# A change to a kernel

A Trainium2 kernel in raw Bass. Each change is traced through the code before it is run; then its result is given, and at the end why.

## The inputs

The reference program's inputs, by name, type and shape:

~~~text
x: float32 [8192, 256]
adj: float32 [8192, 8192]
L0_gnn_W: float32 [256, 256]
L0_gnn_We: float32 [8, 1]
L0_gnn_be: float32 [8]
L0_gnn_a_src: float32 [8, 32]
L0_gnn_a_dst: float32 [8, 32]
L0_gnn_Wr: float32 [256, 256]
L0_gnn_br: float32 [256]
L0_ffn_W_fx: float32 [512, 256]
L0_ffn_b_fx: float32 [512]
L0_ffn_W_x: float32 [512, 256]
L0_ffn_b_x: float32 [512]
L0_ffn_W_slice: float32 [64, 64]
L0_ffn_b_slice: float32 [64]
L0_ffn_temperature: float32 [1, 8, 1, 1]
L0_ffn_hy_in_w: float32 [1168, 512]
L0_ffn_hy_conv_w: float32 [640, 3]
L0_ffn_hy_conv_b: float32 [640]
L0_ffn_hy_dt_bias: float32 [8]
L0_ffn_hy_A_log: float32 [8]
L0_ffn_hy_D: float32 [8]
L0_ffn_hy_fcD_w: float32 [8, 512]
L0_ffn_hy_norm_w: float32 [512]
L0_ffn_hy_out_w: float32 [512, 512]
L0_ffn_out_w: float32 [256, 512]
L0_ffn_out_b: float32 [256]
~~~

## The kernel

This version passes the check below. Parts that the changes do not touch are left out, as marked.

~~~python
from contextlib import ExitStack
import numpy as np
import concourse.bass as bass
from concourse import mybir
P = 128
H = 8
D = 32
C = 256
G = 64
S = H * G
NS = 64
KC = 3
ROW = C + H
NCH = 12
CAND = 8 * NCH
K = 24
GR = 4
GROUPS = K // GR
BY_VECTOR, BY_POOL, BY_SCALAR = (0, 1), (2, 3), (4, 5)
EPS = 1e-5
BIG = 1e30
NV_ABS = 7
NV_DA = 16
NV_CONV = 30
NV_ACT = 36
NV_DECAY = 40
NV_MIX = 50
NV_MS = 60
NV_Y = 64
NA_YT = 11
ALU = mybir.AluOpType
ACT = mybir.ActivationFunctionType
F32 = mybir.dt.float32
U32 = mybir.dt.uint32
I32 = mybir.dt.int32
AX = mybir.AxisListType
ds = bass.ds
class Steps:
    def __init__(self, eng, sem, gate=None):
        self.eng, self.sem, self.n, self.base, self.gate = eng, sem, 0, 0, gate
    def __call__(self, ins):
        self.n += 1
        ins.then_inc(self.sem, 1)
        self.eng.wait_ge(self.sem, self.base + self.n)
        if self.gate is not None:
            self.eng.sem_inc(self.gate, 1)
def wait(eng, sem, value):
    if isinstance(value, int) and value <= 0:
        return
    eng.wait_ge(sem, value)
def loop(eng, n, body):
    body(0)
    if n > 1:
        with eng.Fori(1, n) as i:
            body(i)
def pipeline(eng, n, body):
    for t in range(4):
        body(t, t, 0)
    if n > 8:
        with eng.Fori(1, n // 4 - 1) as i:
            for j in range(4):
                body(i * 4 + j, j, i)
    for t in range(n - 4, n + 1):
        body(t, t % 4, t // 4)
def has(t, n):
    return not isinstance(t, int) or 0 <= t < n
def flat(ap):
    return ap.rearrange("p a c -> p (a c)")
def chunk_bounds(n):
    return [n * c // NCH for c in range(NCH + 1)]
def build(nc, t):
    N = t["x"].shape[0]
    NT = N // P
    XQ = 8
    TQ = NT // XQ
    node_table = nc.dram_tensor("node_table", [N, ROW], F32, kind="Internal").ap()
    residual_rows = nc.dram_tensor("residual_rows", [N, C], F32, kind="Internal").ap()
    weights_t = nc.dram_tensor("slice_weights_t", [NT, P, S], F32, kind="Internal").ap()
    bounds = chunk_bounds(N)
    with ExitStack() as ctx:
        def sb(name, shape, dt=F32, c=ctx):
            return c.enter_context(nc.sbuf_tensor(name, shape, dt))
        def sem(name):
            return ctx.enter_context(nc.semaphore(name))
        def ps(name, shape, c):
            return c.enter_context(nc.psum_tensor(name, [P, 512], F32))[:, 0:shape[1]]
        x_sb = sb("x_sb", [P, NT, C])
        src_score = sb("src_score", [P, NT, H])
# ... lines 89 to 109 left out
        with ExitStack() as c1:
# ... lines 111 to 149 left out
            with nc.Block() as block:
                @block.sync
                def _(sp):
                    for dst, src in loads:
                        sp.dma_start(dst, src).then_inc(weights_in, 16)
                    xr = t["x"].rearrange("(t p) c -> p t c", p=P)
                    for q in range(XQ):
                        sp.dma_start(x_sb[:, q * TQ:(q + 1) * TQ, :], xr[:, q * TQ:(q + 1) * TQ, :]).then_inc(x_in[q], 16)
                    with sp.Fori(0, NT // 2) as i:
                        for u in range(2):
                            rows = sp.snap((i * 2 + u) * P)
                            sp.wait_ge(h_copied, (i * 2 + u) + 1)
                            sp.dma_start(node_table[ds(rows, P), :], row_out[:, u, :]).then_inc(row_stored[u], 16)
                    rr = residual_rows.rearrange("(t p) c -> p t c", p=P)
                    sp.wait_ge(r_added, NT)
                    for q in range(XQ):
                        sp.dma_start(rr[:, q * TQ:(q + 1) * TQ, :], x_sb[:, q * TQ:(q + 1) * TQ, :]).then_inc(residual_stored, 16)
                    for u in range(2):
                        sp.wait_ge(row_stored[u], 16 * (NT // 2))
                    sp.wait_ge(residual_stored, 16 * XQ)
                @block.tensor
                def _(pe):
                    pe.wait_ge(weights_in, 16 * len(loads))
                    for c in range(2):
                        for b in range(2):
# ... lines 175 to 181 left out
                    for c in range(2):
# ... lines 183 to 186 left out
                        mm.then_inc(prep_pe, 1)
                    def turn(tile, u):
                        pe.wait_ge(xn_done, tile + 1)
                        wait(pe, xt_copied, tile - 1)
                        for b in range(2):
                            mm = pe.transpose(p_t[u][:, b * P:(b + 1) * P], xn[:, u, b * P:(b + 1) * P], ident[:])
                        mm.then_inc(xt_done, 1)
                    def products(tile, u):
                        pe.wait_ge(xt_copied, tile + 1)
                        wait(pe, h_copied, tile - 1)
                        wait(pe, r_added, tile - 1)
                        for b in range(2):
                            mm = pe.matmul(p_h[u][:], xn_t[:, u, b * P:(b + 1) * P], w_cat[:, b, :],
# ... lines 200 to 205 left out
                    def pair(i):
                        for u in range(2):
                            turn(i * 2 + u + 1, 1 - u)
                            products(i * 2 + u, u)
# ... lines 210 to 215 left out
                def _(act):
                    act.wait_ge(var_done, 1)
                    nc.scalar.activation(rstd[:], var[:], ACT.Sqrt).then_inc(std_done, 1)
                    def copy_rows(tile, u):
                        wait(act, r_done, tile - 1)
                        act.wait_ge(xt_done, tile + 1)
                        nc.scalar.copy(xn_t[:, u, :], p_t[u][:]).then_inc(xt_copied, 1)
                    def copy_features(tile, u, i):
                        wait(act, row_stored[u], i * 16)
                        act.wait_ge(h_done, tile + 1)
                        nc.scalar.copy(row_out[:, u, :], p_h[u][:, 0:ROW]).then_inc(h_copied, 1)
                    def pair(i):
                        for u in range(2):
                            copy_rows(i * 2 + u + 1, 1 - u)
                            copy_features(i * 2 + u, u, i)
                    copy_rows(0, 0)
                    loop(act, NT // 2 - 1, pair)
                    copy_rows(NT - 1, 1)
                    copy_features(NT - 2, 0, NT // 2 - 1)
                    copy_features(NT - 1, 1, NT // 2 - 1)
                @block.vector
                def _(dve):
                    step = Steps(dve, prep_dve)
                    dve.wait_ge(weights_in, 16 * len(loads))
                    step(nc.vector.tensor_copy(bx_wide[:], bx[:].unsqueeze(2).broadcast_to([G, H, P])))
                    step(nc.vector.tensor_scalar(temp[:], temp[:], 1e-6, None, ALU.max))
# ... lines 242 to 246 left out
                    recip = sem("recip")
                    nc.vector.reciprocal(temp[:], temp[:]).then_inc(recip, 1)
                    dve.wait_ge(recip, 1)
                    for c in range(2):
# ... lines 251 to 258 left out
                    dve.wait_ge(std_done, 1)
                    nc.vector.reciprocal(rstd[:], rstd[:]).then_inc(rstd_done, 1)
                    dve.wait_ge(rstd_done, 1)
                    def normalise(tile, u):
                        wait(dve, xt_done, tile - 1)
                        nc.vector.tensor_scalar(xn[:, u, :], flat(x_sb[:, ds(tile, 1), :]),
                                                mean[:, ds(tile, 1)], rstd[:, ds(tile, 1)],
                                                ALU.subtract, ALU.mult).then_inc(xn_done, 1)
                    def residual(tile, u):
                        dve.wait_ge(h_copied, tile + 1)
# ... lines 269 to 272 left out
                        xt = flat(x_sb[:, ds(tile, 1), :])
                        nc.vector.tensor_tensor(xt, xt, p_r[u][:], ALU.add).then_inc(r_added, 1)
                    def pair(i):
                        normalise(i * 2 + 1, 1)
                        residual(i * 2, 0)
                        normalise(i * 2 + 2, 0)
                        residual(i * 2 + 1, 1)
# ... lines 280 to 285 left out
                def _(pool):
                    pool.wait_ge(weights_in, 16 * len(loads))
                    with pool.Fori(0, NT) as i:
                        pool.wait_ge(xn_done, i + 1)
                        xt = flat(x_sb[:, ds(i, 1), :])
                        nc.gpsimd.tensor_tensor(xt, xt, br[:], ALU.add).then_inc(br_added, 1)
        over = sb("over", [P, 2, NT])
        over_flag = sb("over_flag", [P, 1])
        over_int = sb("over_int", [P, 1], I32)
        with ExitStack() as c2:
            adj = sb("adj", [P, 2, N], c=c2)
            near = sb("near", [P, 2, K, ROW], c=c2)
            base = sb("base", [P, CAND], c=c2)
            we = sb("we", [P, H], c=c2)
            vals = sb("vals", [P, CAND], c=c2)
            where = sb("where", [P, CAND], U32, c=c2)
            keys = sb("keys", [P, 4, CAND], c=c2)
            key = sb("key", [P, 2, 4 * 8], c=c2)
            edge = sb("edge", [P, K], c=c2)
            column = sb("column", [P, 2, K], U32, c=c2)
            none = sb("none", [P, K], c=c2)
            picked = sb("picked", [P, K, CAND], c=c2)
            z = sb("z", [P, K, H], c=c2)
            edge_score = sb("edge_score", [P, 2, K, H], c=c2)
            gone = sb("gone", [P, 2, K], c=c2)
            w = sb("w", [P, 2, K, H], c=c2)
            stat = sb("stat", [P, 3, H], c=c2)
            p_o = [ps(f"p_o{u}", [P, C], c2) for u in range(2)]
            consts_in = sem("a_consts_in")
            adj_in = [sem(f"adj_in{u}") for u in range(2)]
            adj_read = sem("adj_read")
            columns_done = sem("columns_done")
            near_in = [sem(f"near_in{u}") for u in range(2)]
            z_done, w_done, w_normed = sem("z_done"), sem("w_done"), sem("w_normed")
            near_scaled_v, near_scaled_p, near_scaled_a = sem("near_scaled_v"), sem("near_scaled_p"), sem("near_scaled_a")
            summed, added = sem("summed"), sem("added")
            listed, soft = sem("listed"), sem("soft")
            cleared = sem("near_cleared")
            gate, pool_gate = sem("gate"), sem("pool_gate")
            flag_max, flag_all, flag_done = sem("flag_max"), sem("flag_all"), sem("flag_done")
            def scale_rows(eng, u, g):
                ks = slice(g * GR, (g + 1) * GR)
                rows = near[:, u, ks, 0:C].rearrange("p k (h d) -> p k h d", h=H)
                return eng.tensor_tensor(rows, rows, w[:, u, ks, :].unsqueeze(3).broadcast_to([P, GR, H, D]), ALU.mult)
            with nc.Block() as block:
                @block.sync
                def _(sp):
                    sp.dma_start(base[:], t["cand_base"]).then_inc(consts_in, 16)
                    sp.dma_start(we[:], t["We"]).then_inc(consts_in, 16)
                    def pair(i):
                        for u in range(2):
                            rows = (i * 2 + u) * P
                            rows = rows if isinstance(rows, int) else sp.snap(rows)
                            wait(sp, adj_read, i * 2 + u - 1)
                            sp.dma_start(adj[:, u, :], t["adj"][ds(rows, P), :]).then_inc(adj_in[u], 16)
                    loop(sp, NT // 2, pair)
                @block.vector
                def _(dve):
                    nc.vector.memset(near[:], 0.0).then_inc(cleared, 1)
                    list_step, soft_step = Steps(dve, listed, gate), Steps(dve, soft)
                    dve.wait_ge(consts_in, 32)
                    def list_edges(tile, u, i):
                        step = list_step
                        step.base, step.n = tile * 13, 0
                        dve.wait_ge(adj_in[u], (i + 1) * 16)
                        dve.sem_inc(gate, 1)
                        for c in range(NCH):
                            ins = nc.vector.max(vals[:, 8 * c:8 * c + 8], adj[:, u, bounds[c]:bounds[c + 1]])
                        step(ins)
                        for c in range(NCH):
                            ins = nc.vector.max_index(where[:, 8 * c:8 * c + 8], vals[:, 8 * c:8 * c + 8],
                                                      adj[:, u, bounds[c]:bounds[c + 1]])
                        ins.then_inc(adj_read, 1)
                        dve.wait_ge(adj_read, tile + 1)
                        step(nc.vector.tensor_tensor(keys[:, 3, :], where[:], base[:], ALU.add))
                        step(nc.vector.scalar_tensor_tensor(keys[:, 0, :], vals[:], 0.0, keys[:, 3, :], ALU.is_gt, ALU.mult))
                        for r in range(3):
                            step(nc.vector.max(key[:, u, 8 * r:8 * r + 8], keys[:, r, :]))
                            step(nc.vector.match_replace(keys[:, r + 1, :], key[:, u, 8 * r:8 * r + 8], keys[:, r, :], 0.0))
                        step(nc.vector.max(key[:, u, K:K + 8], keys[:, 3, :]))
                        nc.vector.tensor_reduce(over[:, 0, ds(tile, 1)], vals[:].rearrange("p (c e) -> p c e", e=8)[:, :, 7],
                                                AX.X, ALU.max)
                        nc.vector.tensor_copy(over[:, 1, ds(tile, 1)], key[:, u, K:K + 1])
                        step(nc.vector.tensor_scalar(none[:], key[:, u, 0:K], 0.0, 4.0 * N, ALU.is_equal, ALU.mult))
                        nc.vector.scalar_tensor_tensor(column[:, u, :], none[:], -1.0, key[:, u, 0:K],
                                                       ALU.add, ALU.add).then_inc(columns_done, 1)
                        for k in range(K):
                            ins = nc.vector.scalar_tensor_tensor(picked[:, k, :], keys[:, 0, :], key[:, u, k:k + 1], vals[:],
                                                                 ALU.is_equal, ALU.mult, accum_out=edge[:, k:k + 1])
                        step(ins)
                        nc.vector.tensor_scalar(gone[:, u, :], key[:, u, 0:K], 0.0, -BIG, ALU.is_equal, ALU.mult)
                        step(nc.vector.tensor_tensor(edge_score[:, u, :, :], edge[:].unsqueeze(2).broadcast_to([P, K, H]),
                                                     we[:].unsqueeze(1).broadcast_to([P, K, H]), ALU.mult))
                    def softmax(tile, u, i):
                        step = soft_step
                        step.base, step.n = tile * 7, 0
                        dve.wait_ge(near_in[u], (i + 1) * 16 * K)
                        step(nc.vector.tensor_tensor(z[:], near[:, u, :, C:ROW],
                                                     src_score[:, ds(tile, 1), :].broadcast_to([P, K, H]), ALU.add))
                        step(nc.vector.tensor_tensor(z[:], z[:], edge_score[:, u, :, :], ALU.add))
                        step(nc.vector.scalar_tensor_tensor(z[:], z[:], 0.2, z[:], ALU.mult, ALU.max))
                        step(nc.vector.tensor_tensor(z[:], z[:], gone[:, u, :].unsqueeze(2).broadcast_to([P, K, H]), ALU.add))
                        step(nc.vector.tensor_reduce(stat[:, 0, :], z[:].rearrange("p k h -> p h k"), AX.X, ALU.max))
                        nc.vector.tensor_tensor(z[:], z[:], stat[:, 0, :].unsqueeze(1).broadcast_to([P, K, H]),
                                                ALU.subtract).then_inc(z_done, 1)
                        dve.wait_ge(w_done, tile + 1)
                        step(nc.vector.tensor_reduce(stat[:, 1, :], w[:, u, :, :].rearrange("p k h -> p h k"), AX.X, ALU.add))
                        step(nc.vector.reciprocal(stat[:, 2, :], stat[:, 1, :]))
                        nc.vector.tensor_tensor(w[:, u, :, :], w[:, u, :, :], stat[:, 2, :].unsqueeze(1).broadcast_to([P, K, H]),
                                                ALU.mult).then_inc(w_normed, 1)
                        dve.wait_ge(w_normed, tile + 1)
                        for g in BY_VECTOR:
                            scale_rows(nc.vector, u, g).then_inc(near_scaled_v, 1)
                    def add(tile, u):
                        dve.wait_ge(summed, (tile + 1) * GROUPS)
                        xt = flat(x_sb[:, ds(tile, 1), :])
                        nc.vector.tensor_tensor(xt, xt, p_o[u][:], ALU.add).then_inc(added, 1)
                    list_edges(0, 0, 0)
                    list_edges(1, 1, 0)
                    softmax(0, 0, 0)
                    with dve.Fori(1, NT // 2) as i:
                        list_edges(i * 2, 0, i)
                        softmax(i * 2 - 1, 1, i - 1)
                        add(i * 2 - 2, 0)
                        list_edges(i * 2 + 1, 1, i)
                        softmax(i * 2, 0, i)
                        add(i * 2 - 1, 1)
                    softmax(NT - 1, 1, NT // 2 - 1)
                    add(NT - 2, 0)
                    add(NT - 1, 1)
                    nc.vector.tensor_reduce(over_flag[:], over[:].rearrange("p a t -> p (a t)"), AX.X, ALU.max).then_inc(flag_max, 1)
                    dve.wait_ge(flag_all, 1)
                    nc.vector.tensor_scalar(over_int[:], over_flag[:], 0.0, None, ALU.is_gt).then_inc(flag_done, 1)
                    dve.wait_ge(flag_done, 1)
                @block.scalar
                def _(act):
                    def pair(i):
                        for u in range(2):
                            tile = i * 2 + u
                            act.wait_ge(z_done, tile + 1)
                            wait(act, near_scaled_p, (tile - 1) * len(BY_POOL))
                            nc.scalar.activation(w[:, u, :, :], z[:], ACT.Exp).then_inc(w_done, 1)
                            act.wait_ge(w_normed, tile + 1)
                            for g in BY_SCALAR:
                                for k in range(g * GR, (g + 1) * GR):
                                    for h in range(H):
                                        part = near[:, u, k, h * D:(h + 1) * D]
                                        ins = nc.scalar.mul(part, part, w[:, u, k, h:h + 1])
                                ins.then_inc(near_scaled_a, 1)
                    loop(act, NT // 2, pair)
                @block.gpsimd
                def _(pool):
                    pool.wait_ge(cleared, 1)
                    def gather(tile, u):
                        pool.wait_ge(columns_done, tile + 1)
                        pool.sem_inc(pool_gate, 1)
                        for g in range(GROUPS):
                            if not isinstance(tile, int) or tile >= 2:
                                pool.wait_ge(summed, (tile - 2) * GROUPS + g + 1)
                                pool.sem_inc(pool_gate, 1)
                            for k in range(g * GR, (g + 1) * GR):
                                pool.indirect_dma_start(
                                    out=near[:, u, k, :], out_offset=None, in_=node_table,
                                    in_offset=bass.IndirectOffsetOnAxis(ap=column[:, u, k:k + 1], axis=0),
                                    bounds_check=N - 1, oob_is_err=False).then_inc(near_in[u], 16)
                    def scale(tile, u):
                        pool.wait_ge(w_normed, tile + 1)
                        for g in BY_POOL:
                            scale_rows(nc.gpsimd, u, g).then_inc(near_scaled_p, 1)
                    def pair(i):
                        gather(i * 2 + 1, 1)
                        scale(i * 2, 0)
                        gather(i * 2 + 2, 0)
                        scale(i * 2 + 1, 1)
                    gather(0, 0)
                    loop(pool, NT // 2 - 1, pair)
                    gather(NT - 1, 1)
                    scale(NT - 2, 0)
                    scale(NT - 1, 1)
                    pool.wait_ge(flag_max, 1)
                    nc.gpsimd.partition_all_reduce(over_flag[:], over_flag[:], P, bass.bass_isa.ReduceOp.max).then_inc(flag_all, 1)
                @block.tensor
                def _(pe):
                    def pair(i):
                        for u in range(2):
                            tile = i * 2 + u
                            wait(pe, added, tile - 1)
                            for groups, scaled in ((BY_VECTOR, near_scaled_v), (BY_POOL, near_scaled_p), (BY_SCALAR, near_scaled_a)):
                                for n, g in enumerate(groups):
                                    pe.wait_ge(scaled, tile * len(groups) + n + 1)
                                    for k in range(g * GR, (g + 1) * GR):
                                        mm = pe.matmul(p_o[u][:], ident[:], near[:, u, k, 0:C], start=k == 0, stop=k == K - 1)
                                    mm.then_inc(summed, 1)
                    loop(pe, NT // 2, pair)
        JB = 4 * P
        NJ = N // JB
        flag = nc.values_load(over_int[0:1, 0:1], min_val=0, max_val=1)
        with nc.If(flag > 0), ExitStack() as c3:
# ... lines 484 to 492 left out
            MAX, BLOCK_MAX, NEW_MAX, DROP, KEEP, SUM, BLOCK_SUM, INV = range(8)
# ... lines 494 to 499 left out
            BEGIN, BLOCK, END = 3, 24, 3
            TILE = BEGIN + NJ * BLOCK + END
            with nc.Block() as block:
                @block.sync
                def _(sp):
                    sp.dma_start(we[:], t["We"]).then_inc(base_in, 16)
                    rr = residual_rows.rearrange("(t p) c -> p t c", p=P)
                    sp.dma_start(x_sb[:], rr).then_inc(base_in, 16)
                    with sp.Fori(0, NT) as i:
                        with sp.Fori(0, NJ) as j:
                            row, col = sp.snap(i * P), sp.snap(j * JB)
                            sp.wait_ge(dv, i * TILE + BEGIN + j * BLOCK)
                            sp.sem_inc(d_gate, 1)
                            sp.dma_start(a[:], t["adj"][ds(row, P), ds(col, JB)]).then_inc(d_in, 16)
                            sp.dma_start(nodes[:], node_table[ds(col, JB), :].rearrange("(b p) c -> p b c", p=P)).then_inc(d_in, 16)
                @block.vector
                def _(dve):
# ... lines 517 to 519 left out
                    def last(ap, n):
                        return ap.unsqueeze(2).broadcast_to([P, ap.shape[1], n])
# ... lines 522 to 565 left out
                def _(act):
                    with act.Fori(0, NT) as i:
                        with act.Fori(0, NJ) as j:
                            block_at = i * NJ + j
                            act.wait_ge(dv, i * TILE + BEGIN + j * BLOCK + 18)
                            nc.scalar.activation(w[:], z[:], ACT.Exp).then_inc(da_, 1)
                            nc.scalar.activation(stat[:, KEEP, :], stat[:, DROP, :], ACT.Exp).then_inc(da_, 1)
                            for h in range(H):
                                act.wait_ge(dp, block_at * 17 + 8 + h + 1)
                                nc.scalar.copy(w_t[:, h, :, :].rearrange("p b i -> p (b i)"), p_x[h % 2][:]).then_inc(da_, 1)
                @block.tensor
                def _(pe):
                    with pe.Fori(0, NT) as i:
                        with pe.Fori(0, NJ) as j:
                            block_at = i * NJ + j
                            dve_at = i * TILE + BEGIN + j * BLOCK
                            for h in range(H):
                                pe.wait_ge(dv, dve_at + (1 if h < 2 else h + 1))
                                for b in range(4):
                                    mm = pe.matmul(p_d[h % 2][:, b * P:(b + 1) * P], dst_wide[:, b, h, :], ident[:],
                                                   start=True, stop=True)
                                mm.then_inc(dp, 1)
                            for h in range(H):
                                pe.wait_ge(da_, block_at * 10 + (2 if h < 2 else h + 1))
                                for b in range(4):
                                    mm = pe.transpose(p_x[h % 2][:, b * P:(b + 1) * P], w[:, h, b * P:(b + 1) * P], ident[:])
                                mm.then_inc(dp, 1)
                            pe.wait_ge(da_, block_at * 10 + 10)
                            for h in range(H):
                                for b in range(4):
                                    mm = pe.matmul(p_a[:, h * D:(h + 1) * D], w_t[:, h, b, :], nodes[:, b, h * D:(h + 1) * D],
                                                   start=b == 0, stop=b == 3)
                            mm.then_inc(dp, 1)
                @block.gpsimd
                def _(pool):
                    pool.wait_ge(base_in, 32)
# ... lines 602 to 622 left out
            def by_head(ap):
                return ap.rearrange("p (h g) -> p h g", h=H)
# ... lines 625 to 633 left out
                    def normalise(tile, j):
                        wait(dve, t1_done, tile - 3)
                        nc.vector.tensor_scalar(xn[:, j, :], flat(x_sb[:, ds(tile, 1), :]),
                                                mean[:, ds(tile, 1)], rstd[:, ds(tile, 1)],
                                                ALU.subtract, ALU.mult).then_inc(xn_done, 1)
# ... lines 639 to 672 left out
                def _(act):
                    act.wait_ge(b_var, 1)
                    nc.scalar.activation(rstd[:], var[:], ACT.Sqrt).then_inc(b_std, 1)
                    def copy_rows(tile, u):
                        act.wait_ge(xt_done, tile + 1)
                        wait(act, logit_done, tile - 1)
                        nc.scalar.copy(xn_t[:, u, :], p_t[u][:]).then_inc(xt_copied, 1)
                    def exponentials(tile, u):
                        wait(act, sw_done, tile - 1)
                        act.wait_ge(shifted, tile + 1)
                        nc.scalar.activation(ex[:, u, :], logit[:, u, :], ACT.Exp).then_inc(ex_done, 1)
                    def copy_weights(tile, u, i):
                        wait(act, swt_stored[u], i * 16)
                        act.wait_ge(swt_done, tile + 1)
                        nc.scalar.copy(sw_t[:, u, :], p_s[u][:]).then_inc(swt_copied, 1)
                    copy_rows(0, 0)
                    copy_rows(1, 1)
                    def body(t, j, i):
                        if has(t, NT):
                            exponentials(t, j % 2)
                        if has(t - 1, NT):
                            copy_weights(t - 1, (j - 1) % 2, i * 2 + (j - 1) // 2)
                        if has(t + 2, NT):
                            copy_rows(t + 2, j % 2)
                    pipeline(act, NT, body)
                    act.wait_ge(t1_done, NT)
                    nc.scalar.copy(t1[:, 1, :], p_1[1][:]).then_inc(t1_copied, 1)
                @block.tensor
                def _(pe):
                    def turn(tile, u, j):
                        pe.wait_ge(xn_done, tile + 1)
                        wait(pe, xt_copied, tile - 1)
                        for b in range(2):
                            mm = pe.transpose(p_t[u][:, b * P:(b + 1) * P], xn[:, j, b * P:(b + 1) * P], ident[:])
                        mm.then_inc(xt_done, 1)
                    def logits(tile, u):
                        pe.wait_ge(xt_copied, tile + 1)
                        wait(pe, shifted, tile - 1)
                        for b in range(2):
                            mm = pe.matmul(p_l[u][:], xn_t[:, u, b * P:(b + 1) * P], wct[:, b, :], start=b == 0, stop=b == 1)
                        mm.then_inc(logit_done, 1)
# ... lines 714 to 735 left out
                def _(pool):
                    pool.wait_ge(sw_done, 1)
                    nc.gpsimd.tensor_copy(slice_sum[:], sw[:, 0, :]).then_inc(sum_done, 1)
                    def add(tile, u):
                        pool.wait_ge(sw_done, tile + 1)
                        pool.wait_ge(sum_done, tile)
                        nc.gpsimd.tensor_tensor(slice_sum[:], slice_sum[:], sw[:, u, :], ALU.add).then_inc(sum_done, 1)
                    add(1, 1)
                    with pool.Fori(1, NT // 2) as i:
                        for u in range(2):
                            add(i * 2 + u, u)
                @block.sync
                def _(sp):
                    def pair(i):
                        for u in range(2):
                            tile = i * 2 + u
                            if not isinstance(tile, int):
                                tile = sp.snap(tile)
                            sp.wait_ge(swt_copied, tile + 1)
                            sp.dma_start(weights_t[ds(tile, 1), :, :].rearrange("a p s -> p (a s)"), sw_t[:, u, :]).then_inc(swt_stored[u], 16)
                    loop(sp, NT // 2, pair)
                    for u in range(2):
                        sp.wait_ge(swt_stored[u], 16 * (NT // 2))
        L = G
        z_out = sb("z_out", [P, 4, C])
        with ExitStack() as c5:
            def w5(name, shape):
                return sb(name, shape, c=c5)
            IN = 2 * S + 2 * NS + 2 * H
# ... lines 765 to 807 left out
                def _(sp):
                    for dst, src in loads5:
                        sp.dma_start(dst, src).then_inc(h_in, 16)
# ... lines 811 to 877 left out
                def _(act):
                    step = Steps(act, ha)
                    act.wait_ge(h_in, 16 * len(loads5))
                    act.wait_ge(hp, 1)
                    step(nc.scalar.copy(sum_row[:], bank[1][0:1, :]))
                    act.wait_ge(hp, 3)
                    step(nc.scalar.copy(u_t[:].rearrange("p b l -> p (b l)"), bank[3][:, 0:4 * L]))
                    step(nc.scalar.activation(a_log[:], a_log[:], ACT.Exp))
                    act.wait_ge(hv, NV_ABS)
                    step(nc.scalar.activation(dt_exp[:], dt_abs[:], ACT.Exp, scale=-1.0))
                    act.wait_ge(hv, NV_ABS + 1)
                    step(nc.scalar.activation(dt_log[:], dt_one[:], ACT.Ln))
                    act.wait_ge(hv, NV_CONV)
                    nc.scalar.activation(tap_x[:], conv_x[:], ACT.Exp, scale=-1.0)
                    step(nc.scalar.activation(tap_bc[:], conv_bc[:], ACT.Exp, scale=-1.0))
                    step(nc.scalar.activation(gate[:], bank[4][0:L, :], ACT.Exp, scale=-1.0))
                    act.wait_ge(hp, 6)
                    step(nc.scalar.copy(x_row[:], bank[6][0:L, :]))
                    act.wait_ge(hv, NV_DECAY)
                    step(nc.scalar.activation(decay[:], decay[:], ACT.Exp))
                    act.wait_ge(hv, NV_MS)
                    step(nc.scalar.activation(ms[:, 2:3], ms[:, 1:2], ACT.Sqrt))
                    act.wait_ge(hp, 8)
                    step(nc.scalar.copy(y_t[:].rearrange("p b l -> p (b l)"), bank[3][:, 0:4 * L]))
                    act.wait_ge(hp, 10)
                    for q in range(2):
                        step(nc.scalar.copy(z_out[:, 2 * q:2 * q + 2, :].rearrange("p a c -> p (a c)"), bank[1 + q][:]))
# ... lines 905 to 1002 left out
                def _(sp):
                    sp.dma_start(out_b[:], t["out_b"]).then_inc(ob_in, 16)
                    def four(i):
                        for u in range(4):
                            tile = i * 4 + u
                            at = tile if isinstance(tile, int) else sp.snap(tile)
                            wait(sp, y_done, i * 4 + u - 3)
                            sp.dma_start(wt[:, u, :], weights_t[ds(at, 1), :, :].rearrange("a p s -> p (a s)")).then_inc(wt_in[u], 16)
                    loop(sp, NT // 4, four)
                @block.tensor
                def _(pe):
                    pe.wait_ge(ob_in, 16)
                    def four(i):
                        for u in range(4):
                            tile = i * 4 + u
                            pe.wait_ge(wt_in[u], (i + 1) * 16)
                            wait(pe, y_added, tile - 1)
                            for q in range(4):
                                pe.matmul(p_y[u % 2][:], wt[:, u, q * P:(q + 1) * P], z_out[:, q, :], start=q == 0, stop=False)
                            pe.matmul(p_y[u % 2][:], ones[0:1, :], out_b[:], start=False, stop=True).then_inc(y_done, 1)
                    loop(pe, NT // 4, four)
                @block.vector
                def _(dve):
                    def pair(i):
                        for u in range(2):
                            tile = i * 2 + u
                            wait(dve, y_stored[u], i * 16)
                            dve.wait_ge(y_done, tile + 1)
                            nc.vector.tensor_tensor(ob[:, u, :], flat(x_sb[:, ds(tile, 1), :]), p_y[u][:],
                                                    ALU.add).then_inc(y_added, 1)
                    loop(dve, NT // 2, pair)
                @block.scalar
                def _(act):
                    def pair(i):
                        for u in range(2):
                            tile = i * 2 + u
                            rows = tile * P
                            rows = rows if isinstance(rows, int) else act.snap(rows)
                            act.wait_ge(y_added, tile + 1)
                            act.dma_start(t["out"][ds(rows, P), :], ob[:, u, :]).then_inc(y_stored[u], 16)
                    loop(act, NT // 2, pair)
                    for u in range(2):
                        act.wait_ge(y_stored[u], 16 * (NT // 2))
def pick(inputs):
    g = {k: np.asarray(v) for k, v in inputs.items()}
    n = g["x"].shape[0]
    def rows(v, m=P):
        return np.broadcast_to(v.reshape(1, -1), (m, v.size))
    a_bd = np.zeros((H * D, 2 * H), g["x"].dtype)
    for h in range(H):
        a_bd[h * D:(h + 1) * D, h] = g["L0_gnn_a_dst"][h]
        a_bd[h * D:(h + 1) * D, H + h] = g["L0_gnn_a_src"][h]
    f = "L0_ffn_"
    b = chunk_bounds(n)
    t = {
        "x": g["x"], "adj": g["adj"],
        "ident": np.eye(P, dtype=np.float32), "ones": np.ones((P, P), np.float32),
        "cand_base": rows(np.repeat(np.asarray(b[:-1], np.float32) + 1, 8)),
        "upto": np.triu(np.ones((G, G), np.float32)), "onward": np.tril(np.ones((G, G), np.float32)),
        "W": g["L0_gnn_W"], "W_t": g["L0_gnn_W"].T, "Wr_t": g["L0_gnn_Wr"].T, "a_bd": a_bd,
        "br": rows(g["L0_gnn_br"]), "be": rows(g["L0_gnn_be"]), "We": rows(g["L0_gnn_We"]),
        "W_x": g[f + "W_x"], "W_slice_t": g[f + "W_slice"].T, "b_x_t": g[f + "b_x"].reshape(H, G).T,
        "b_slice": rows(g[f + "b_slice"]), "temp": rows(g[f + "temperature"]),
        "W_fx_t": g[f + "W_fx"].T, "b_fx": g[f + "b_fx"].reshape(1, S),
        "hy_in_t": g[f + "hy_in_w"].T, "hy_out_t": g[f + "hy_out_w"].T, "out_w_t": g[f + "out_w"].T,
        "fcD_t": g[f + "hy_fcD_w"].T, "conv_w": g[f + "hy_conv_w"], "conv_b_x": g[f + "hy_conv_b"][:S].reshape(4, P).T,
        "conv_b_bc": g[f + "hy_conv_b"][S:].reshape(2, NS).T,
        "dt_bias": rows(np.concatenate([g[f + "hy_dt_bias"]] * 2), G), "A_log": rows(g[f + "hy_A_log"], G),
        "hy_D": rows(g[f + "hy_D"], G), "norm_w": rows(g[f + "hy_norm_w"], G), "out_b": g[f + "out_b"].reshape(1, C),
    }
    return {k: np.ascontiguousarray(v) for k, v in t.items()}
def kernel(**inputs):
# ... lines 1075 to 1078 left out
    t = {k: nc.dram_tensor(f"in_{k}", v.shape, mybir.dt.from_np(v.dtype), kind="ExternalInput").ap() for k, v in arrays.items()}
    t["out"] = nc.dram_tensor("out", arrays["x"].shape, F32, kind="ExternalOutput").ap()
# ... lines 1081 to 1084 left out
~~~

## The check

Each version is built for the chip and then run in the instruction-level simulator with its race detector on. The run must end, and the outputs must be finite and agree with the reference within bounds. A version can fail by a data race, a semaphore race, a deadlock, NaN or inf, wrong values, a read of memory that it has not written, or a refusal by the build. The simulator fills memory that was never written with NaN and refuses most reads of bytes that still belong to an earlier tile.

## Change 1, to the kernel above

~~~diff
--- before.py
+++ after.py
@@ -44,6 +44,20 @@
         self.eng.wait_ge(self.sem, self.base + self.n)
         if self.gate is not None:
             self.eng.sem_inc(self.gate, 1)
+class Chain:
+    def __init__(self, eng, sem, gate):
+        self.eng, self.sem, self.gate, self.base, self.n = eng, sem, gate, 0, 0
+    def at(self, base, n):
+        self.base, self.n = base, n
+        return self
+    def after_last(self):
+        if not isinstance(self.base, int) or self.base + self.n > 0:
+            self.eng.wait_ge(self.sem, self.base + self.n)
+            self.eng.sem_inc(self.gate, 1)
+        return self
+    def step(self, ins):
+        self.n += 1
+        return ins.then_inc(self.sem, 1)
 def wait(eng, sem, value):
     if isinstance(value, int) and value <= 0:
         return
@@ -297,8 +311,8 @@
             near = sb("near", [P, 2, K, ROW], c=c2)
             base = sb("base", [P, CAND], c=c2)
             we = sb("we", [P, H], c=c2)
-            vals = sb("vals", [P, CAND], c=c2)
-            where = sb("where", [P, CAND], U32, c=c2)
+            vals = sb("vals", [P, 2, CAND], c=c2)
+            where = sb("where", [P, 2, CAND], U32, c=c2)
             keys = sb("keys", [P, 4, CAND], c=c2)
             key = sb("key", [P, 2, 4 * 8], c=c2)
             edge = sb("edge", [P, K], c=c2)
@@ -306,7 +320,7 @@
             none = sb("none", [P, K], c=c2)
             picked = sb("picked", [P, K, CAND], c=c2)
             z = sb("z", [P, K, H], c=c2)
-            edge_score = sb("edge_score", [P, 2, K, H], c=c2)
+            edge_score = sb("edge_score", [P, K, H], c=c2)
             gone = sb("gone", [P, 2, K], c=c2)
             w = sb("w", [P, 2, K, H], c=c2)
             stat = sb("stat", [P, 3, H], c=c2)
@@ -316,10 +330,10 @@
             adj_read = sem("adj_read")
             columns_done = sem("columns_done")
             near_in = [sem(f"near_in{u}") for u in range(2)]
-            z_done, w_done, w_normed = sem("z_done"), sem("w_done"), sem("w_normed")
+            w_done, w_normed = sem("w_done"), sem("w_normed")
             near_scaled_v, near_scaled_p, near_scaled_a = sem("near_scaled_v"), sem("near_scaled_p"), sem("near_scaled_a")
             summed, added = sem("summed"), sem("added")
-            listed, soft = sem("listed"), sem("soft")
+            maxed, listed, picked_all, soft = sem("maxed"), sem("listed"), sem("picked_all"), sem("soft")
             cleared = sem("near_cleared")
             gate, pool_gate = sem("gate"), sem("pool_gate")
             flag_max, flag_all, flag_done = sem("flag_max"), sem("flag_all"), sem("flag_done")
@@ -342,77 +356,127 @@
                 @block.vector
                 def _(dve):
                     nc.vector.memset(near[:], 0.0).then_inc(cleared, 1)
-                    list_step, soft_step = Steps(dve, listed, gate), Steps(dve, soft)
+                    listing, softening = Chain(dve, listed, gate), Chain(dve, soft, gate)
                     dve.wait_ge(consts_in, 32)
-                    def list_edges(tile, u, i):
-                        step = list_step
-                        step.base, step.n = tile * 13, 0
-                        dve.wait_ge(adj_in[u], (i + 1) * 16)
-                        dve.sem_inc(gate, 1)
-                        for c in range(NCH):
-                            ins = nc.vector.max(vals[:, 8 * c:8 * c + 8], adj[:, u, bounds[c]:bounds[c + 1]])
-                        step(ins)
-                        for c in range(NCH):
-                            ins = nc.vector.max_index(where[:, 8 * c:8 * c + 8], vals[:, 8 * c:8 * c + 8],
-                                                      adj[:, u, bounds[c]:bounds[c + 1]])
-                        ins.then_inc(adj_read, 1)
-                        dve.wait_ge(adj_read, tile + 1)
-                        step(nc.vector.tensor_tensor(keys[:, 3, :], where[:], base[:], ALU.add))
-                        step(nc.vector.scalar_tensor_tensor(keys[:, 0, :], vals[:], 0.0, keys[:, 3, :], ALU.is_gt, ALU.mult))
-                        for r in range(3):
-                            step(nc.vector.max(key[:, u, 8 * r:8 * r + 8], keys[:, r, :]))
-                            step(nc.vector.match_replace(keys[:, r + 1, :], key[:, u, 8 * r:8 * r + 8], keys[:, r, :], 0.0))
-                        step(nc.vector.max(key[:, u, K:K + 8], keys[:, 3, :]))
-                        nc.vector.tensor_reduce(over[:, 0, ds(tile, 1)], vals[:].rearrange("p (c e) -> p c e", e=8)[:, :, 7],
-                                                AX.X, ALU.max)
-                        nc.vector.tensor_copy(over[:, 1, ds(tile, 1)], key[:, u, K:K + 1])
-                        step(nc.vector.tensor_scalar(none[:], key[:, u, 0:K], 0.0, 4.0 * N, ALU.is_equal, ALU.mult))
-                        nc.vector.scalar_tensor_tensor(column[:, u, :], none[:], -1.0, key[:, u, 0:K],
-                                                       ALU.add, ALU.add).then_inc(columns_done, 1)
-                        for k in range(K):
-                            ins = nc.vector.scalar_tensor_tensor(picked[:, k, :], keys[:, 0, :], key[:, u, k:k + 1], vals[:],
-                                                                 ALU.is_equal, ALU.mult, accum_out=edge[:, k:k + 1])
-                        step(ins)
-                        nc.vector.tensor_scalar(gone[:, u, :], key[:, u, 0:K], 0.0, -BIG, ALU.is_equal, ALU.mult)
-                        step(nc.vector.tensor_tensor(edge_score[:, u, :, :], edge[:].unsqueeze(2).broadcast_to([P, K, H]),
-                                                     we[:].unsqueeze(1).broadcast_to([P, K, H]), ALU.mult))
-                    def softmax(tile, u, i):
-                        step = soft_step
-                        step.base, step.n = tile * 7, 0
-                        dve.wait_ge(near_in[u], (i + 1) * 16 * K)
-                        step(nc.vector.tensor_tensor(z[:], near[:, u, :, C:ROW],
-                                                     src_score[:, ds(tile, 1), :].broadcast_to([P, K, H]), ALU.add))
-                        step(nc.vector.tensor_tensor(z[:], z[:], edge_score[:, u, :, :], ALU.add))
-                        step(nc.vector.scalar_tensor_tensor(z[:], z[:], 0.2, z[:], ALU.mult, ALU.max))
-                        step(nc.vector.tensor_tensor(z[:], z[:], gone[:, u, :].unsqueeze(2).broadcast_to([P, K, H]), ALU.add))
-                        step(nc.vector.tensor_reduce(stat[:, 0, :], z[:].rearrange("p k h -> p h k"), AX.X, ALU.max))
-                        nc.vector.tensor_tensor(z[:], z[:], stat[:, 0, :].unsqueeze(1).broadcast_to([P, K, H]),
-                                                ALU.subtract).then_inc(z_done, 1)
-                        dve.wait_ge(w_done, tile + 1)
-                        step(nc.vector.tensor_reduce(stat[:, 1, :], w[:, u, :, :].rearrange("p k h -> p h k"), AX.X, ALU.add))
-                        step(nc.vector.reciprocal(stat[:, 2, :], stat[:, 1, :]))
-                        nc.vector.tensor_tensor(w[:, u, :, :], w[:, u, :, :], stat[:, 2, :].unsqueeze(1).broadcast_to([P, K, H]),
-                                                ALU.mult).then_inc(w_normed, 1)
-                        dve.wait_ge(w_normed, tile + 1)
-                        for g in BY_VECTOR:
-                            scale_rows(nc.vector, u, g).then_inc(near_scaled_v, 1)
+                    v = nc.vector
+                    LIST, SOFT = 10, 9
+                    def largest(tile, u, i, c):
+                        if c == 0:
+                            dve.wait_ge(adj_in[u], (i + 1) * 16)
+                            wait(dve, picked_all, tile - 1)
+                            dve.sem_inc(gate, 1)
+                        ins = v.max(vals[:, u, 8 * c:8 * c + 8], adj[:, u, bounds[c]:bounds[c + 1]])
+                        if c == NCH - 1:
+                            ins.then_inc(maxed, 1)
+                    def locate(tile, u, c):
+                        if c == 0:
+                            dve.wait_ge(maxed, tile + 1)
+                            dve.sem_inc(gate, 1)
+                        at = slice(8 * c, 8 * c + 8)
+                        ins = v.max_index(where[:, u, at], vals[:, u, at], adj[:, u, bounds[c]:bounds[c + 1]])
+                        if c == NCH - 1:
+                            ins.then_inc(adj_read, 1)
+                    def compact(tile, u, n):
+                        chain = listing.at(tile * LIST, n)
+                        if n == 0:
+                            dve.wait_ge(adj_read, tile + 1)
+                            chain.step(v.tensor_tensor(keys[:, 3, :], where[:, u, :], base[:], ALU.add))
+                        elif n == 1:
+                            chain.after_last().step(v.scalar_tensor_tensor(keys[:, 0, :], vals[:, u, :], 0.0, keys[:, 3, :],
+                                                                           ALU.is_gt, ALU.mult))
+                        elif n < 8:
+                            r = (n - 2) // 2
+                            at = slice(8 * r, 8 * r + 8)
+                            chain.after_last()
+                            if n % 2 == 0:
+                                chain.step(v.max(key[:, u, at], keys[:, r, :]))
+                            else:
+                                chain.step(v.match_replace(keys[:, r + 1, :], key[:, u, at], keys[:, r, :], 0.0))
+                        elif n == 8:
+                            chain.after_last().step(v.max(key[:, u, K:K + 8], keys[:, 3, :]))
+                            chain.step(v.tensor_scalar(none[:], key[:, u, 0:K], 0.0, 4.0 * N, ALU.is_equal, ALU.mult))
+                        elif n == 9:
+                            chain.at(tile * LIST, LIST).after_last()
+                            v.scalar_tensor_tensor(column[:, u, :], none[:], -1.0, key[:, u, 0:K],
+                                                   ALU.add, ALU.add).then_inc(columns_done, 1)
+                        elif n == 10:
+                            v.tensor_reduce(over[:, 0, ds(tile, 1)], vals[:, u, :].rearrange("p (c e) -> p c e", e=8)[:, :, 7],
+                                            AX.X, ALU.max)
+                            v.tensor_copy(over[:, 1, ds(tile, 1)], key[:, u, K:K + 1])
+                            v.tensor_scalar(gone[:, u, :], key[:, u, 0:K], 0.0, -BIG, ALU.is_equal, ALU.mult)
+                    def pick(tile, u, k):
+                        ins = v.scalar_tensor_tensor(picked[:, k, :], keys[:, 0, :], key[:, u, k:k + 1], vals[:, u, :],
+                                                     ALU.is_equal, ALU.mult, accum_out=edge[:, k:k + 1])
+                        if k == K - 1:
+                            ins.then_inc(picked_all, 1)
+                    def soften(tile, u, i, n):
+                        chain = softening.at(tile * SOFT, n)
+                        if n == 0:
+                            dve.wait_ge(picked_all, tile + 1)
+                            chain.step(v.tensor_tensor(edge_score[:], edge[:].unsqueeze(2).broadcast_to([P, K, H]),
+                                                       we[:].unsqueeze(1).broadcast_to([P, K, H]), ALU.mult))
+                        elif n == 1:
+                            dve.wait_ge(near_in[u], (i + 1) * 16 * K)
+                            chain.step(v.tensor_tensor(z[:], near[:, u, :, C:ROW],
+                                                       src_score[:, ds(tile, 1), :].broadcast_to([P, K, H]), ALU.add))
+                        elif n == 2:
+                            chain.after_last().step(v.tensor_tensor(z[:], z[:], edge_score[:], ALU.add))
+                        elif n == 3:
+                            chain.after_last().step(v.scalar_tensor_tensor(z[:], z[:], 0.2, z[:], ALU.mult, ALU.max))
+                        elif n == 4:
+                            chain.after_last().step(v.tensor_tensor(z[:], z[:], gone[:, u, :].unsqueeze(2).broadcast_to([P, K, H]),
+                                                                    ALU.add))
+                        elif n == 5:
+                            chain.after_last().step(v.tensor_reduce(stat[:, 0, :], z[:].rearrange("p k h -> p h k"), AX.X, ALU.max))
+                        elif n == 6:
+                            chain.after_last()
+                            chain.step(v.tensor_tensor(z[:], z[:], stat[:, 0, :].unsqueeze(1).broadcast_to([P, K, H]),
+                                                       ALU.subtract))
+                        elif n == 7:
+                            dve.wait_ge(w_done, tile + 1)
+                            chain.step(v.tensor_reduce(stat[:, 1, :], w[:, u, :, :].rearrange("p k h -> p h k"), AX.X, ALU.add))
+                        elif n == 8:
+                            chain.after_last().step(v.reciprocal(stat[:, 2, :], stat[:, 1, :]))
+                        elif n == 9:
+                            chain.after_last()
+                            v.tensor_tensor(w[:, u, :, :], w[:, u, :, :], stat[:, 2, :].unsqueeze(1).broadcast_to([P, K, H]),
+                                            ALU.mult).then_inc(w_normed, 1)
+                        elif n - 10 < len(BY_VECTOR):
+                            if n == 10:
+                                dve.wait_ge(w_normed, tile + 1)
+                            scale_rows(v, u, BY_VECTOR[n - 10]).then_inc(near_scaled_v, 1)
                     def add(tile, u):
                         dve.wait_ge(summed, (tile + 1) * GROUPS)
                         xt = flat(x_sb[:, ds(tile, 1), :])
-                        nc.vector.tensor_tensor(xt, xt, p_o[u][:], ALU.add).then_inc(added, 1)
-                    list_edges(0, 0, 0)
-                    list_edges(1, 1, 0)
-                    softmax(0, 0, 0)
-                    with dve.Fori(1, NT // 2) as i:
-                        list_edges(i * 2, 0, i)
-                        softmax(i * 2 - 1, 1, i - 1)
-                        add(i * 2 - 2, 0)
-                        list_edges(i * 2 + 1, 1, i)
-                        softmax(i * 2, 0, i)
-                        add(i * 2 - 1, 1)
-                    softmax(NT - 1, 1, NT // 2 - 1)
-                    add(NT - 2, 0)
-                    add(NT - 1, 1)
+                        v.tensor_tensor(xt, xt, p_o[u][:], ALU.add).then_inc(added, 1)
+                    def turn(t, u, i):
+                        for c in range(NCH):
+                            if has(t, NT):
+                                largest(t, u, i, c)
+                            if has(t - 1, NT):
+                                compact(t - 1, 1 - u, c)
+                            if has(t - 2, NT) and c == 0:
+                                soften(t - 2, u, i - 1, 0)
+                            if has(t - 3, NT) and c == 2:
+                                add(t - 3, 1 - u)
+                        for c in range(NCH):
+                            if has(t, NT):
+                                locate(t, u, c)
+                            if has(t - 1, NT):
+                                if c == 0:
+                                    dve.wait_ge(columns_done, t)
+                                    wait(dve, soft, (t - 2) * SOFT + 1)
+                                for k in range(c * K // NCH, (c + 1) * K // NCH):
+                                    pick(t - 1, 1 - u, k)
+                            if has(t - 2, NT):
+                                soften(t - 2, u, i - 1, c + 1)
+                    for t in range(4):
+                        turn(t, t % 2, t // 2)
+                    with dve.Fori(2, NT // 2) as i:
+                        for u in range(2):
+                            turn(i * 2 + u, u, i)
+                    for t in range(NT, NT + 3):
+                        turn(t, t % 2, t // 2)
                     nc.vector.tensor_reduce(over_flag[:], over[:].rearrange("p a t -> p (a t)"), AX.X, ALU.max).then_inc(flag_max, 1)
                     dve.wait_ge(flag_all, 1)
                     nc.vector.tensor_scalar(over_int[:], over_flag[:], 0.0, None, ALU.is_gt).then_inc(flag_done, 1)
@@ -422,7 +486,7 @@
                     def pair(i):
                         for u in range(2):
                             tile = i * 2 + u
-                            act.wait_ge(z_done, tile + 1)
+                            act.wait_ge(soft, tile * 9 + 7)
                             wait(act, near_scaled_p, (tile - 1) * len(BY_POOL))
                             nc.scalar.activation(w[:, u, :, :], z[:], ACT.Exp).then_inc(w_done, 1)
                             act.wait_ge(w_normed, tile + 1)
~~~

### Trace

1. The hunks, in order.
- New class `Chain`: sets a base and a count, waits for the sum, increments a gate, attaches one increment per step.
- `vals` and `where` become `[P, 2, CAND]`, indexed by `u`.
- `edge_score` becomes `[P, K, H]`, single.
- `z_done` goes; `maxed` and `picked_all` are added.
- The vector block: `list_edges` and `softmax` become `largest`, `locate`, `compact`, `pick`, `soften`, interleaved by `turn(t, u, i)` over four tiles in flight. `soft` now counts 9 a tile and `listed` 10.
- The scalar block waits on `soft` at `tile * 9 + 7` instead of on `z_done`.

2. Space and names. CAND is 96, so `vals` and `where` each grow by 384 bytes per partition; `edge_score` shrinks by 24·8·4 = 768. The net is zero. `for t in range(4)` makes `t` local to the vector function; nothing in that function indexes the dict `t[...]`. The local `pick` hides the module's `pick` only inside it. Operands are still of the old dtypes, with the same operations.

3. Does `listed` really advance by 10? In `compact`, n = 0 and n = 1 give one each, n = 2 to 7 give six, n = 8 gives two (`key[:, u, K:K + 8]` and `none`). That is 10. The waits: n = 1 needs base+1, n = 7 needs base+7, n = 8 needs base+8, and n = 9 calls `chain.at(tile * LIST, LIST)`, so base+10. For tile 0 these are 1..8 and 10; for tile 5, 51..58 and 60. Each consumer waits for its producer: `match_replace` at n = 3 waits for the `max` at n = 2. Then n = 10 reads `key[:, u, K:K+1]` after the base+10 wait. n = 11 does nothing.

4. Does `soft` advance by 9? n = 0 to 6 give seven, n = 7 and 8 one each. n = 2 waits for base+2, which covers both `edge_score` and the first `z`. n = 6 is the seventh, so the scalar engine's `tile * 9 + 7` means that the subtracted `z` is ready: 7 for tile 0, 16 for tile 1. The eighth increment follows `dve.wait_ge(w_done, tile + 1)`. n = 8 waits for base+8, n = 9 for base+9. n runs 1..12 in the second loop; 10 and 11 scale groups 0 and 1, and 12 falls through, since 2 is not below 2. All increments come from one FIFO engine, so no foreign increment can meet a wait.

5. First turns by hand. t = 0: `largest(0)`, `locate(0)`, where `locate` waits `maxed` ≥ 1. t = 1: `largest(1)` into slot 1, `compact(0, 0)` waits `adj_read` ≥ 1; then `pick(0)` waits `columns_done` ≥ 1, and `wait(dve, soft, -8)` returns. t = 2: `largest(2)` waits `picked_all` ≥ 1; `compact(1, 1)`, `soften(0, 0, 0, ·)`, `pick(1)` waits `soft` ≥ 1. t = 3 adds `add(0, 0)`, with `summed` ≥ 6. The picks divide as 2 per c, 24 in all.

6. Can `vals[:, u]` be overwritten too soon? `largest(t)` writes the slot of t-2. Its readers are `compact(t-2)` and `pick(t-2)`, and `wait(dve, picked_all, tile - 1)` means that picks through t-2 are complete. The FIFO order puts the `compact` readers before those picks. `where[:, u]` has its reader at n = 0 of `compact(t-2)`, already waited for by n = 1. Closed.

7. `keys[:, 0]` is single. `compact(t-1)` writes it at n = 1, while `pick(t-2)` reads it in the turn before. For t < NT the wait in `largest` at c = 0 covers it. At t = NT `largest` is skipped; does the wait vanish? `soften(NT-2, ..., 0)` at c = 0 does `dve.wait_ge(picked_all, tile + 1)`, which is NT-1, before c = 1 issues n = 1. At c = 0 only `keys[:, 3]` is written, and its last reader (n = 8 of the earlier tile) was waited for at n = 9. The order holds, by that single line.

8. `edge` and `edge_score`, both single. `pick(t-1)` overwrites `edge` that `soften(t-2, 0)` reads: `wait(dve, soft, (t - 2) * SOFT + 1)` is exactly that step. `edge_score` of t-2 is written when its reader, n = 2 of t-3, has been passed by the n = 3 wait. `picked` of t-2 is complete by `picked_all`.

9. `z`, `stat` and `gone`. `z` of t-2 is written at n = 1; the scalar engine's read of t-3 ended with `w_done`, waited for at n = 7 of t-3. `stat[:, 2]` is read at n = 9, whose `w_normed` is waited for at n = 10. `gone[:, u]` carries no increment, but the picks follow it on the strict FIFO queue, and `soften(·, 0)` waits for `picked_all` before n = 4 reads it. `w[:, u]` is rewritten by Exp after `soft` ≥ tile·9+7, which follows the vector's `scale_rows` of tile-2; the Pool reads are held by `near_scaled_p`.

10. `column[:, 1-u]` is written by `compact(t-1)` at n = 9 while gather(t-3) may still read it. `soften(t-3, ·, 1)` waited for `near_in` at 16·K·(i+1) in turn t-1, so that gather has landed; per the Trainium skill (DMA: Bandwidth & Descriptors) the full increment shows landed data. The index: tile t-2 has (t-2)//2 = i-1, as passed.

11. Deadlock. Turn T needs gather(T-2) landed: its columns come from turn T-1, and its `summed` wait needs tile T-4 scaled. The vector did that in turn T-2; Pool's order is gather(T-3), scale(T-4), gather(T-2). PE for T-4 needs `added` ≥ T-5, that is `add(T-6)`, turn T-3. `add(T-3)` needs scale(T-3), behind gather(T-2) in Pool, whose columns were issued in turn T-1; PE there needs `add(T-5)`, turn T-2. Of Pool's work, Exp of T-2 waits directly for scale(T-4) only. The sync engine's load of tile t needs `adj_read` ≥ t-1, reached in turn t-2. No cycle.

12. Middle and tail. The `Fori` runs t = 4..NT-1 with `i` from 2 and `u` static, so the slots stay constants and `has` returns True for expressions. t = NT: `compact`/`pick` NT-1, `soften(NT-2)`, `add(NT-3, 1)`. t = NT+1: `soften(NT-1, 1, NT//2-1)`, `add(NT-2, 0)`. t = NT+2: `add(NT-1, 1)`. Every tile gets each stage once, and `over` is complete before the final reduce through the later `picked_all` waits.

13. Weighing. No count, slot or cross-engine wait came out wrong. The riskiest new access is the write to `keys[:, 0]` at t = NT, closed by `dve.wait_ge(picked_all, tile + 1)` in `soften` at n = 0; next is `edge`, closed by the `soft` wait in `turn`. The residual doubt is the builder's handling of the many register expressions in the longer loop body. The forecast is a pass.

Verdict before the run: it passes the check (chance of passing: 88 in 100).

### Result

The version passed the check.

## Why change 1 passed

A near version failed with a data race:

~~~text
RaceCondition: Single-core race (core 0)
WRITE(vals) without proper synchronization with prior op READ(vals) which is DVE instruction #545, but this WRITE is only synchronized with DVE instructions through #509.
[cut]
~~~

From that version to this one:

~~~diff
--- before.py
+++ after.py
@@ -364,4 +364,5 @@
                         if c == 0:
                             dve.wait_ge(adj_in[u], (i + 1) * 16)
+                            wait(dve, picked_all, tile - 1)
                             dve.sem_inc(gate, 1)
                         ins = v.max(vals[:, u, 8 * c:8 * c + 8], adj[:, u, bounds[c]:bounds[c + 1]])
@@ -465,4 +466,5 @@
                                 if c == 0:
                                     dve.wait_ge(columns_done, t)
+                                    wait(dve, soft, (t - 2) * SOFT + 1)
                                 for k in range(c * K // NCH, (c + 1) * K // NCH):
                                     pick(t - 1, 1 - u, k)
~~~

The easiest break is slot reuse of `vals`. `largest(t)` writes `vals[:, u]`, the slot of tile t-2, whose 24 picks were issued in the second half of turn t-1. `wait(dve, picked_all, tile - 1)` asks for t-1 increments, so the picks through tile t-2 have completed first: for t = 2 it asks for 1, the increment of tile 0's last pick.

The near version lacked this line. Its message says `WRITE(vals)` followed a `READ(vals)` at DVE #545 while ordered only through #509. The likely pair is `v.max` in `largest` against a `pick` of tile t-2; the message does not name them. Program order on one engine did not satisfy the checker; a waited-for completion did. The Trainium skill (VectorE: DVE Perf Modes) likewise says the drain between Vector instructions does not make a read-after-write safe. That page does not measure this write-after-read case on a chip, and no run here shows it.

The old kernel had one `vals`, but it ended each pick run with `step(ins)`, which waited at once.

The rule comes from the message: a Vector write needs a wait or an explicit drain that covers the earlier Vector reader's completion. The other counts hold: `listed` gains 10 per tile, `soft` 9.

The trace in hindsight. The forecast was right. Step 6 decided it: it names the reuse of `vals[:, u]` and closes it with the `picked_all` wait, the line the near version shows to be needed. Its list of readers is incomplete, though: `max_index` in `locate(t-2)` also reads `vals[:, u]`. It is issued in turn t-2, before those picks on the same FIFO engine, so the same wait covers it.

Step 7 is false in "by that single line": at t = NT, `compact` n = 1 also waits for n = 0's `listed` increment, an instruction issued after all picks of tile NT-2 on the same FIFO engine. Step 13 repeats it by resting that write on `picked_all` alone and ranking `keys[:, 0]` riskiest, above `vals`.

The result settles step 13's doubt about the builder's register expressions. No step rested on left-out lines.

To carry over. When Vector stages of several tiles are interleaved over two-slot buffers, check that each slot's overwrite waits for the completion of the last reader two tiles back, since the checker does not accept issue order on the engine as that proof.
